# A change to a kernel

A Trainium2 kernel in raw Bass. Each change is traced through the code before it is run; then its result is given, and at the end why.

## The inputs

From the reference program:

~~~python
kernel_name = 'mk_conv_attn_hybrid_d2_conv_nhwc256_r4_418cd7'
~~~

The reference program's inputs, by name, type and shape:

~~~text
x: float32 [32, 56, 56, 64]
L0_conv_kernel: float32 [3, 3, 64, 64]
L1_attn_Wk: float32 [64, 64]
L1_attn_bk: float32 [64]
L1_attn_Wq: float32 [64, 64]
L1_attn_bq: float32 [64]
L1_attn_Wv: float32 [64, 64]
L1_attn_bv: float32 [64]
L1_attn_Wr: float32 [64, 64]
L1_attn_br: float32 [64]
L1_ffn_Wg: float32 [64, 8]
L1_ffn_bg: float32 [8]
L1_ffn_W1: float32 [8, 64, 256]
L1_ffn_b1: float32 [8, 256]
L1_ffn_W2: float32 [8, 256, 64]
L1_ffn_b2: float32 [8, 64]
~~~

## The kernel

This version passes the check below. Parts that the changes do not touch are left out, as marked.

~~~python
from contextlib import ExitStack
import concourse.bass as bass
from concourse import mybir
F32 = mybir.dt.float32
F32R = mybir.dt.float32r
ALU = mybir.AluOpType
ACT = mybir.ActivationFunctionType
AX = mybir.AxisListType
IMAGES, HW, C = 32, 56, 64
PAIRS = IMAGES // 2
TOKENS = HW * HW
J = TOKENS // 64
NB = 7
JB = J // NB
BL = JB * 64
ROWS = HW // NB
TQ, TR = 112, 28
LC = 112
CH = BL // LC
NCH = NB * CH
PADW, PADH = HW + 2, HW + 1
E, HID = 8, 256
NQ = E * HID // 128
HB = 4
EPS = 1e-5
CONV_EPS = 0.001
GROUPS = 64 // 8
NEG = -3.0e38
JG = ((0, 4), (4, 7))
def plan():
    steps = []
    def at(slot, name, *args, behind=0):
        steps.append((round(slot, 3), len(steps), name, args, behind))
    for s in range(NB * NQ):
        b, q = divmod(s, NQ)
        at(s, "ffn", b, q, behind=1)
        if q % 2 == 1:
            at(s, "y", b, q // 2, behind=1)
        if q == 0 and b >= 1:
            at(s + 4.4, "fin", b - 1, behind=1)
    last = NB * NQ
    at(last, "start")
    at(last + .1, "start_wb")
    at(last + .3, "fin", NB - 1, behind=1)
    def second(b, s, behind=0):
        at(s, "ln_a", 1, b, behind=behind)
# ... lines 47 to 72 left out
    for b in range(NB):
# ... lines 74 to 79 left out
        at(s + 2.8, "ln_c", 0, b)
        k, qv0, qv1, qs = (4.1, 4.6, 5.2, 6.3) if b < NB - 1 else (4.1, 4.8, 4.85, 4.9)
        at(s + k, "k", b)
        at(s + qv0, "qv", b, 0)
# ... lines 84 to 96 left out
    for b, s in enumerate((75, 81, 87, 93, 19, 23, 27)):
        second(b, s, behind=int(b >= FIRST_BEHIND))
    for b, s in enumerate((91, 97, 97, 98, 98, 102, 113)):
        at(s, "res", b)
    steps.sort(key=lambda x: (x[0], x[1]))
    return [(name, args, behind) for _, _, name, args, behind in steps]
FIRST_BEHIND = 4
SCHEDULE = plan()
PRE_KINDS = ("tx", "gs", "cv", "yt", "k", "qv", "qb", "kt", "ctx", "m", "out", "xf", "lg", "wt", "fin")
FILLS = [(s[0],) + s[1] for s in SCHEDULE if s[0] in PRE_KINDS]
BEHIND = {(s[0],) + s[1]: s[2] for s in SCHEDULE if s[0] in PRE_KINDS}
FILLS_FIRST = [f for f in FILLS if not BEHIND[f]]
FILLS_LAST = [f for f in FILLS if BEHIND[f]]
assert len(FILLS) % 2 == 0 and len(FILLS_FIRST) % 2 == 0
def build_program(nc, x, conv, Wk, bk, Wq, bq, Wv, bv, Wr, br, Wg, bg, W1, b1, W2, b2, out):
    ctx = ExitStack()
    with ctx:
        def sb(name, shape, dt=F32):
            return ctx.enter_context(nc.sbuf_tensor(name, shape, dt))
        def sem(name):
            return ctx.enter_context(nc.semaphore(name))
# ... lines 118 to 121 left out
        QT = pad_qv[:, 0:NCH * 128].rearrange("p (h k) -> p h k", k=128)
        VT = pad_qv[:, NCH * 128:].rearrange("p (h k) -> p h k", k=128)
        conv_y = sb("conv_y", [128, TOKENS])
        keys = sb("keys", [128, TOKENS])
        ln_x = sb("ln_x", [128, 2, JB, C])
        ln_sq = sb("ln_sq", [128, JB, C])
        ln_s = sb("ln_s", [128, 2, 5, JB])
        Q = sb("Q", [128, 2, BL])
# ... lines 130 to 138 left out
        acc = sb("acc", [128, 2, JB, 64])
        out_sb = sb("out_sb", [128, 2, JB, C])
        W1hi = sb("W1hi", [128, E * HID], F32R)
        W1lo = sb("W1lo", [128, E * HID], F32R)
        W2s = sb("W2s", [128, NQ, C])
        Wg2 = sb("Wg2", [128, 2, E], F32R)
        conv_w = sb("conv_w", [128, 6, C])
        WT4 = sb("WT4", [128, 4, 128])
        sel = sb("sel", [128, E, 128], F32R)
        ident = sb("ident", [128, 128])
        head_mask = sb("head_mask", [128, 128])
        pair_mean = sb("pair_mean", [128, 128])
        pair_diff = sb("pair_diff", [128, 128])
        ctx_m = sb("ctx_m", [128, 128])
        mix = ctx_m
        bqv = sb("bqv", [LC, 256])
        bkr = sb("bkr", [128, 2])
        b1T = sb("b1T", [128, NQ])
        b2T = sb("b2T", [128, E])
        bg_sb = sb("bg_sb", [128, E])
        rev = sb("rev", [128, E])
        bns = sb("bns", [128, 2, NB, 6])
        gn = sb("gn", [128, 20])
        mhalf = sb("mhalf", [128, JB])
        euler = sb("euler", [128, JB])
        kst = sb("kst", [128, NB])
        kred = sb("kred", [128, 3])
        lg = sb("lg", [128, 5, JB, E])
        gs7 = sb("gs7", [128, 9, JB])
        w32 = sb("w32", [128, 2, JB, 32])
        w1_raw = keys[:, 0:E * HID]
        sel_raw = conv_y[:, 0:E * 128].rearrange("p (e m) -> p e m", e=E)
        w_raw = conv_y[:, E * 128:E * 128 + 512].rearrange("p (w m) -> p w m", w=4)
        conv_raw = conv_y[:, 1536:1536 + 384].rearrange("p (w m) -> p w m", w=6)
        conv_abs = conv_y[:, 1920:1920 + 384].rearrange("p (w m) -> p w m", w=6)
        wg_raw = conv_y[:, 2304:2304 + E]
        KT = raw_kt
        psum = ctx.enter_context(nc.psum_tensor("psum", [128, 8, 512], F32))
        PRE0, YBS, FB = 4, (3, 6), 7
        def sems(names):
            return {name: sem(name) for name in names.split()}
        S = sems("weights_loaded consts_pool consts_dve weights_t x_loaded0 x_loaded1 raw_loaded00 raw_loaded01 raw_loaded10 raw_loaded11 "
                 "pre_full0 pre_full1 pre_free0 pre_free1 wb_full wb_free "
                 "h_full h_ready h_used y_free acc_added out_stored0 out_stored1 res_copied "
                 "gn_dve gn_pool ln_dve ln_pool ln_act hi_dve hl_pool qs_dve kmax_dve exp_act qmul_pool "
                 "gate_dve lg_dve gate_pool")
        PER = dict(x_loaded0=16, x_loaded1=16, raw_loaded00=32, raw_loaded01=32, raw_loaded10=32, raw_loaded11=32,
                   wb_full=NB * E, wb_free=NB * E,
                   h_full=2 * NB * NQ, h_ready=2 * NB * NQ, h_used=NB * NQ, y_free=NB * E,
                   acc_added=NB * (E - 1), out_stored0=16 * 4, out_stored1=16 * 3, res_copied=NB,
                   gn_dve=12, gn_pool=1, ln_dve=2 * NB * 5, ln_pool=2 * NB, ln_act=2 * NB, hi_dve=NB, hl_pool=NB,
                   qs_dve=4 * NB, kmax_dve=2, exp_act=2, qmul_pool=NB,
                   gate_dve=20 * NB, lg_dve=NB, gate_pool=NB)
        def at(name, n, c):
            value = n * PER[name] + max(c, 0)
            return S[name], max(value, 0) if isinstance(value, int) else value
        def place(n, fill):
            turn = n + BEHIND[fill]
            before = len(FILLS_FIRST) // 2 + (turn - 1) * (len(FILLS) // 2)
            fills = FILLS
            if isinstance(turn, int) and turn <= 0:
                before, fills = 0, FILLS_FIRST
            elif isinstance(turn, int) and turn == PAIRS:
                fills = FILLS_LAST
            k = fills.index(fill)
            return k % 2, before + k // 2
        def bank_of(n, *fill):
            return psum[:, PRE0 + place(n, fill)[0], :]
        def filled(n, *fill):
            if isinstance(n, int) and n < 0:
                return S["pre_full0"], 0
            bank, before = place(n, fill)
            return S[f"pre_full{bank}"], before + 1
        def empty(n, *fill):
            bank, before = place(n, fill)
            return S[f"pre_free{bank}"], before
        def emptied(n, *fill):
            if isinstance(n, int) and n < 0:
                return S["pre_free0"], 0
            bank, before = place(n, fill)
            return S[f"pre_free{bank}"], before + 1
        def drained(n, *fills, by=None):
            last = {}
            for fill in sorted(fills, key=FILLS.index):
                bank, before = place(n, fill)
                last[bank] = before + 1
            return [(S[f"pre_free{bank}"], value) for bank, value in last.items()
                    if by is None or place(n, by)[0] != bank]
        def latest(kind, n, steps):
            last = {}
            for offset, fill in sorted(steps, key=lambda s: (s[0] + BEHIND[s[1]], FILLS.index(s[1]))):
                if not (isinstance(n, int) and n + offset < 0):
                    bank, before = place(n + offset, fill)
                    last[bank] = before + 1
            return [(S[f"{kind}{bank}"], value) for bank, value in last.items()]
        def all_filled(n, *steps):
            return latest("pre_full", n, steps)
        def all_drained(n, *steps):
            return latest("pre_free", n, steps)
        def pre_free(n, fill):
            return S[f"pre_free{place(n, fill)[0]}"]
        xp = x.rearrange("(n i) h w c -> n i (h w c)", i=2)
        op = out.rearrange("(n i) h w c -> n i (h w c)", i=2)
        def turns(eng, pre, ffn):
            def turn(n, front, back):
                for name, args, behind in SCHEDULE:
                    if (behind and back) or (not behind and front):
                        step = ffn if name in ("ffn", "y", "start", "start_wb") else pre
                        if step is not None:
                            step(n - behind, name, *args)
            turn(0, True, False)
            turn(1, True, True)
            with eng.Fori(2, PAIRS) as n:
                turn(n, True, True)
            turn(PAIRS, False, True)
        block = ctx.enter_context(nc.Block())
        @block.sync
        def _(sp):
            def row(n):
                return n if isinstance(n, int) else bass.ds(n, 1)
            def pre(n, name, *a):
                if name == "tx" and a == (0, 0):
                    if isinstance(n, int) and n == 0:
                        sp.wait_ge(S["consts_dve"], 1)
                    sp.wait_ge(*filled(n - 1, "ctx"))
                    load_raw_at(n, 0, 0)
                    load_raw_at(n, 0, 1)
                if name == "gs":
                    sp.wait_ge(*at("res_copied", n - 1, NB))
                    load_tok_at(n, 0, 0, JB * FIRST_BEHIND)
                if name == "cv" and a == (NB - 1,):
                    sp.wait_ge(*at("ln_dve", n, 0))
                    load_tok_at(n, 1, JB * FIRST_BEHIND, J)
                if name == "raw_free":
                    sp.wait_ge(*filled(n, "tx", 0, 3 if a[1] == 0 else 6))
                    load_raw_at(n, 1, a[1])
                if name == "fin":
                    b = a[0]
                    sp.wait_ge(*emptied(n, "fin", b))
                    dst = op[row(n)]
                    if not isinstance(n, int):
                        dst = dst.rearrange("o i m -> (o i) m")
                    dst = dst.rearrange("i (p j c) -> (i p) j c", p=64, c=C)
                    sp.dma_start(dst[:, JB * b:JB * b + JB, :], out_sb[:, b % 2, :, :]).then_inc(S[f"out_stored{b % 2}"], 16)
            def load_raw_at(n, i, part):
                src = xp[row(n), i]
                if not isinstance(n, int):
                    src = src.rearrange("o m -> (o m)")
                r = slice(16 * part, min(16 * part + 16, TR))
                body = src.rearrange("(q r c) -> q r c", q=TQ, r=TR)
                loaded = S[f"raw_loaded{i}{part}"]
                sp.dma_start(raw_kt[0:TQ, r, 64:128], body[:, r]).then_inc(loaded, 16)
                sp.dma_start(raw_kt[2:TQ, r, 0:64], body[0:TQ - 2, r]).then_inc(loaded, 16)
            def load_tok_at(n, part, j0, j1):
                src = xp[row(n)]
                if not isinstance(n, int):
                    src = src.rearrange("o i m -> (o i) m")
                src = src.rearrange("i (p j c) -> (i p) j c", p=64, c=C)
                sp.dma_start(x_tok[:, j0:j1, :], src[:, j0:j1, :]) \
                    .then_inc(S[f"x_loaded{part}"], 16)
            turns(sp, pre, None)
            sp.wait_ge(*at("out_stored0", PAIRS, 0))
            sp.wait_ge(*at("out_stored1", PAIRS, 0))
        @block.gpsimd
        def _(pool):
            count = 0
            def const(ins):
                nonlocal count
                count += 1
                ins.then_inc(S["consts_pool"], 1)
                pool.wait_ge(S["consts_pool"], count)
            const(pool.memset(ident[:, :], 0.0))
            const(pool.affine_select(out=ident[:, :], in_=ident[:, :], compare_op=ALU.not_equal, fill=1.0,
                                     base=0, pattern=[[-1, 128]], channel_multiplier=1))
            const(pool.memset(head_mask[:, :], 1.0))
            hm = head_mask[:, :].rearrange("p (g k) -> p g k", k=GROUPS)
            const(pool.affine_select(out=hm, in_=hm, compare_op=ALU.is_ge, fill=0.0, base=0,
                                     pattern=[[-GROUPS, 16], [0, GROUPS]], channel_multiplier=1))
            const(pool.affine_select(out=hm, in_=hm, compare_op=ALU.is_ge, fill=0.0, base=GROUPS - 1,
                                     pattern=[[GROUPS, 16], [0, GROUPS]], channel_multiplier=-1))
            const(pool.memset(pair_mean[:, :], 0.0))
            const(pool.memset(pair_diff[:, :], 0.0))
            for m, signs in ((pair_mean, (0.5, 0.5)), (pair_diff, (0.5, -0.5))):
                for half in range(2):
                    for u in range(2):
                        v = m[64:128, 64 * half:64 * half + 64].rearrange("p (g u) -> p g u", u=2)
                        const(pool.affine_select(out=v, in_=v, compare_op=ALU.not_equal, fill=signs[u], base=-u,
                                                 pattern=[[-2, 32], [0, 2]], channel_multiplier=1))
            pool.wait_ge(S["consts_dve"], 2)
            for i in range(2):
                for part in range(2):
                    v = sel_raw[64 * i:64 * i + 64, :, 64 * i:64 * i + 64]
                    const(pool.affine_select(out=v, in_=v, compare_op=ALU.not_equal, fill=1.0, base=-E * part,
                                             pattern=[[-1, E], [0, 64]], channel_multiplier=1))
            assert count == POOL_CONSTS
            def ln_at(layer, b):
                return layer * NB + b
            def pre(n, name, *a):
                if name == "gs_end":
                    pool.wait_ge(*at("gn_dve", n, 6))
                    pool.tensor_tensor(gn[:, 14:16], gn[:, 12:14], mhalf[:, 0:2], ALU.pow).then_inc(S["gn_pool"], 1)
                elif name == "ln_b":
                    k = ln_at(*a)
                    pool.wait_ge(*at("ln_dve", n, 5 * k + 4))
                    pool.tensor_tensor(ln_s[:, k % 2, 4, :], ln_s[:, k % 2, 3, :], mhalf[:, :], ALU.pow) \
                        .then_inc(S["ln_pool"], 1)
                elif name == "hl":
                    b = a[0]
                    k = ln_at(1, b)
                    pool.wait_ge(*at("hi_dve", n, b + 1))
                    pool.tensor_tensor(xhl[:, b % 2, :, 1, :].bitcast(F32R), ln_x[:, k % 2, :, :],
                                       xhl[:, b % 2, :, 0, :], ALU.subtract).then_inc(S["hl_pool"], 1)
                elif name == "qn":
                    b = a[0]
                    pool.wait_ge(*at("qs_dve", n, 2 * NB + 2 * b + 2))
                    q = QT[0:LC, CH * b:CH * b + CH, :].rearrange("p c (g k) -> p (c g) k", k=GROUPS)
                    pool.tensor_tensor(q, q, q_sum[:, b % 2, :].unsqueeze(2).to_broadcast(
                        [LC, CH * 16, GROUPS]), ALU.mult).then_inc(S["qmul_pool"], 1)
                elif name == "gate_b":
                    b = a[0]
                    pool.wait_ge(*at("gate_dve", n, 20 * b + 12))
                    pool.tensor_tensor(gs7[:, 5, :], euler[:, :], gs7[:, 4, :], ALU.pow).then_inc(S["gate_pool"], 1)
            def ffn(n, name, *a):
                if name == "y" and a[1] >= 1:
                    b, e = a
                    pool.wait_ge(*at("y_free", n, b * E + e + 1))
                    pool.wait_ge(*at("acc_added", n, b * (E - 1) + e - 1))
                    s = acc[:, b % 2, :, :].rearrange("p j c -> p (j c)")
                    pool.tensor_tensor(s, s, y_tmp[:, e % 2, :], ALU.add).then_inc(S["acc_added"], 1)
            turns(pool, pre, ffn)
        @block.scalar
        def _(act):
            loads = 0
            def load(dst, src):
                nonlocal loads
                act.dma_start(dst, src, allow_slow_non_contiguous=True).then_inc(S["weights_loaded"], 16)
                loads += 1
            act.wait_ge(S["consts_dve"], 2)
            for i in range(2):
                h = slice(64 * i, 64 * i + 64)
                for w, mat in enumerate((Wq, Wv, Wk, Wr)):
                    load(w_raw[h, w, h], mat)
                load(w1_raw[h, :].rearrange("d (e h) -> d e h", e=E), W1.rearrange("e d h -> d e h"))
                load(wg_raw[h, :], Wg)
                load(bkr[h, 0:1], bk.rearrange("(c o) -> c o", o=1))
                load(bkr[h, 1:2], br.rearrange("(c o) -> c o", o=1))
                load(b2T[h, :], b2.rearrange("e c -> c e"))
                load(bqv[:, h], bq.unsqueeze(0).to_broadcast([LC, 64]))
                load(bqv[:, 128 + 64 * i:192 + 64 * i], bv.unsqueeze(0).to_broadcast([LC, 64]))
                load(conv_raw[h, 0:3, :], conv[i].rearrange("x ci co -> ci x co"))
            load(conv_raw[64:128, 3:6, :], conv[2].rearrange("x ci co -> ci x co"))
            load(W2s[:, :, :], W2.rearrange("e (k p) c -> p (e k) c", p=128))
            load(b1T[:, :], b1.rearrange("e (k p) -> p (e k)", p=128))
            load(bg_sb[:, :], bg.unsqueeze(0).to_broadcast([128, E]))
            assert loads == WEIGHT_LOADS
            def pre(n, name, *a):
# ... lines 395 to 399 left out
                elif name == "tx":
                    i, g = a
                    src = bank_of(n, name, *a)
                    used = [(-1, ("qb", NB - 1)), (-1, ("ctx",))] if a == (0, 0) else []
                    for full in all_filled(n, (0, fill), *used):
                        act.wait_ge(*full)
                    dst = xpad[:, i, 0:HW, 1:1 + HW].rearrange("p r (h q) -> p r h q", h=2)[:, :, :, 4 * g:4 * g + 4]
                    act.copy(dst, src[:, 0:448].rearrange("p (k r h) -> p r h k", k=4, h=2)) \
                        .then_inc(pre_free(n, (name,) + a), 1)
                elif name == "cv":
                    b = a[0]
                    src = bank_of(n, name, b)
                    used = [(-1, ("yt", NB - 1, 1))] if b == 0 else []
                    for full in all_filled(n, (0, fill), *used):
                        act.wait_ge(*full)
                    act.activation(conv_y[:, BL * b:BL * b + BL], src[:, 0:BL], ACT.Relu) \
                        .then_inc(pre_free(n, (name,) + a), 1)
                elif name == "qb":
                    b = a[0]
                    for full in all_filled(n, (0, fill), *([(0, ("out", b - 2))] if b >= 2 else [])):
                        act.wait_ge(*full)
                    src = bank_of(n, name, b)
# ... lines 422 to 437 left out
            def wb(n, b, e):
                act.wait_ge(*at("wb_full", n, b * E + e + 1))
                act.wait_ge(*at("y_free", n, b * E + e - 1))
                act.copy(wb_sb[:, e % 2, :], psum[:, FB, 0:BL]).then_inc(S["wb_free"], 1)
            def gelu(n, s):
                if isinstance(n, int) and n == 0 and s == 0:
                    act.wait_ge(S["weights_loaded"], 16 * WEIGHT_LOADS)
                act.wait_ge(*at("h_used", n, s + 1 - HB))
                for i in range(2):
                    k = 2 * s + i
                    act.wait_ge(*at("h_full", n, k + 1))
                    act.activation(h_sb[:, s % HB, i, :], psum[:, k % 3, 0:BL], ACT.Gelu,
                                   bias=b1T[:, s % NQ:s % NQ + 1]).then_inc(S["h_ready"], 1)
            def ffn(n, name, *a):
# ... lines 452 to 455 left out
                if name == "ffn":
                    b, q = a
                    s = b * NQ + q
                    if s + 1 < NB * NQ:
                        gelu(n, s + 1)
                    if q % 2 == 0 and (b, q // 2) != (NB - 1, E - 1):
                        x = b * E + q // 2 + 1
                        wb(n, x // E, x % E)
            turns(act, pre, ffn)
        @block.tensor
        def _(pe):
            pe.wait_ge(S["consts_pool"], POOL_CONSTS)
            def prepare_weights():
                pe.wait_ge(S["weights_loaded"], 16 * WEIGHT_LOADS)
                for w in range(4):
                    ins = pe.transpose(psum[:, 0, 128 * w:128 * w + 128], w_raw[:, w, :], ident[:, :])
                ins.then_inc(S["weights_t"], 1)
                pe.wait_ge(S["consts_dve"], DVE_CONSTS)
            def pre(n, name, *a):
                if name not in PRE_KINDS:
                    return
                if name == "gs" and isinstance(n, int) and n == 0:
                    prepare_weights()
                dst, full = bank_of(n, name, *a), S[f"pre_full{place(n, (name,) + a)[0]}"]
                pe.wait_ge(*empty(n, name, *a))
                if name == "tx":
# ... lines 482 to 484 left out
                    for r in range(4):
                        ins = pe.transpose(dst[:, TQ * r:TQ * r + TQ], raw_kt[0:TQ, 4 * g + r, :],
                                           ident[0:TQ, 0:TQ])
                elif name == "gs":
                    pe.wait_ge(*at("gn_dve", n, 4))
                    pe.matmul(dst[:, 0:4], pair_mean[:, :], gn[:, 0:4], start=True, stop=True)
                    ins = pe.matmul(dst[:, 4:8], pair_diff[:, :], gn[:, 0:4], start=True, stop=True)
                elif name == "cv":
                    b = a[0]
                    last_row = min(ROWS * b + ROWS, HW - 1)
                    pe.wait_ge(*at("gn_dve", n, 9 + last_row // 14))
                    for t in range(6):
                        r0, dx = ROWS * b + t // 3, t % 3
                        for i in range(2):
                            ins = pe.matmul(dst[64 * i:64 * i + 64, 0:BL], conv_w[:, t, :],
                                            xpad[:, i, r0:r0 + ROWS, dx:dx + HW], start=(t == 0), stop=(t == 5))
                elif name == "yt":
# ... lines 502 to 505 left out
                    for j in range(*JG[g]):
                        o = 128 * (j - JG[g][0])
                        if o == 0:
                            ins = pe.matmul(dst[0:64, o:o + 128], cols[:, JB * b + j, :], ident[:, :],
                                            start=True, stop=True)
                        else:
                            ins = pe.transpose(dst[0:64, o:o + 128], cols[:, JB * b + j, :], ident[:, :])
                elif name == "k":
                    b = a[0]
                    pe.wait_ge(*at("ln_dve", n, 5 * b + 5))
                    ins = pe.matmul(dst[:, 0:BL], WT4[:, 2, :], ln_x[:, b % 2, :, :].rearrange("p j c -> p (j c)"),
                                    start=True, stop=True)
                elif name == "qv":
# ... lines 519 to 521 left out
                    for c in range(2):
                        o = LC * (2 * g + c)
                        ins = pe.matmul(dst[0:LC, 256 * c:256 * c + 256], t[:, o:o + LC],
                                        WT4[:, 0:2, :].rearrange("p w m -> p (w m)"), start=True, stop=True)
                elif name == "qb":
                    b = a[0]
                    pe.wait_ge(*at("qmul_pool", n, b + 1))
                    for c in range(CH):
                        ins = pe.transpose(dst[:, LC * c:LC * c + LC], QT[0:LC, CH * b + c, :],
                                           ident[0:LC, 0:LC])
                elif name == "kt":
                    b = a[0]
                    pe.wait_ge(*at("exp_act", n, 1))
                    for c in range(CH):
                        o = BL * b + LC * c
                        ins = pe.transpose(dst[0:LC, 128 * c:128 * c + 128], keys[:, o:o + LC], ident[:, :])
                elif name == "ctx":
                    for free in drained(n, ("kt", NB - 2), ("kt", NB - 1), by=(name,) + a):
                        pe.wait_ge(*free)
                    for c in range(NCH):
                        ins = pe.matmul(dst[:, 0:128], VT[0:LC, c, :], KT[0:LC, c, :],
                                        start=(c == 0), stop=(c == NCH - 1))
                elif name == "m":
                    for free in drained(n, ("ctx",), by=(name,) + a):
                        pe.wait_ge(*free)
                    ins = pe.matmul(dst[:, 0:128], ctx_m[:, :], WT4[:, 3, :], start=True, stop=True)
                elif name == "out":
                    b = a[0]
                    for free in drained(n, ("m",), ("qb", b), by=(name,) + a):
                        pe.wait_ge(*free)
                    ins = pe.matmul(dst[:, 0:BL], mix[:, :], Q[:, b % 2, :], start=True, stop=True)
                elif name == "xf":
                    b, g = a
                    pe.wait_ge(*at("hl_pool", n, b + 1))
                    for j in range(*JG[g]):
                        o = 128 * (j - JG[g][0])
                        ins = pe.transpose(dst[:, o:o + 128], xhl[:, b % 2, j, :, :].rearrange("p a c -> p (a c)"),
                                           ident[:, :])
                elif name == "lg":
# ... lines 561 to 566 left out
                elif name == "wt":
                    b, g = a
                    pe.wait_ge(*at("gate_dve", n, 20 * b + 20))
                    for j in range(*JG[g]):
                        o = 128 * (j - JG[g][0])
                        ins = pe.transpose(dst[0:32, o:o + 128], w32[:, b % 2, j, :], ident[:, :])
                elif name == "fin":
                    b = a[0]
                    pe.wait_ge(*at("acc_added", n, (E - 1) * (b + 1)))
                    sums = acc[:, b % 2, :, :].rearrange("p j t -> p (j t)")
                    for j in range(0, JB, 2):
# ... lines 578 to 594 left out
            def wb(n, b, e):
                pe.wait_ge(*at("wb_free", n, b * E + e))
                if e == 0:
                    for free in drained(n, ("wt", b, 0), ("wt", b, 1)):
                        pe.wait_ge(*free)
                pe.matmul(psum[:, FB, 0:BL], sel[:, e, :], wT[:, JB * b:JB * b + JB, :], start=True, stop=True) \
                    .then_inc(S["wb_full"], 1)
# ... lines 602 to 623 left out
        def _(dve):
            count = 0
            def const(ins, hold=True):
                nonlocal count
                count += 1
                ins.then_inc(S["consts_dve"], 1)
                if hold:
                    dve.wait_ge(S["consts_dve"], count)
# ... lines 632 to 638 left out
            const(dve.memset(wT[:, :, :].bitcast(F32), 0.0))
            dve.wait_ge(S["consts_pool"], POOL_CONSTS)
            const(dve.tensor_copy(sel[:, :, :], sel_raw))
            def prepare_weights():
# ... lines 643 to 661 left out
                def done(ins):
                    ins.then_inc(S["ln_dve"], 1)
# ... lines 664 to 688 left out
            def gate(n, name, b):
                steps = {"gate_a": 0, "gate_b": 5, "gate_c": 12, "gate_d": 18}[name]
                def done(ins):
                    nonlocal steps
                    steps += 1
                    ins.then_inc(S["gate_dve"], 1)
                    dve.wait_ge(*at("gate_dve", n, 20 * b + steps))
                def each(k):
                    return gs7[:, k, :].unsqueeze(2).to_broadcast([128, JB, E])
# ... lines 698 to 707 left out
                elif name == "gate_b":
                    done(dve.scalar_tensor_tensor(rest, one, NEG, logits, ALU.mult, ALU.add))
                    done(dve.tensor_reduce(gs7[:, 2, :], rest, AX.X, ALU.max))
                    done(dve.tensor_tensor(t, rest, each(2), ALU.is_equal))
# ... lines 712 to 715 left out
                elif name == "gate_c":
                    dve.wait_ge(*at("gate_pool", n, b + 1))
                    done(dve.tensor_scalar(gs7[:, 6, :], gs7[:, 5, :], 1.0, None, ALU.add))
                    done(dve.reciprocal(gs7[:, 7, :], gs7[:, 6, :]))
                    done(dve.tensor_tensor(gs7[:, 8, :], gs7[:, 5, :], gs7[:, 7, :], ALU.mult))
                    done(dve.tensor_tensor(one, one, each(7), ALU.mult))
                    done(dve.tensor_tensor(two, two, each(8), ALU.mult))
                    done(dve.tensor_tensor(t, one, two, ALU.add))
                else:
                    if b >= 2:
                        dve.wait_ge(*filled(n, "wt", b - 2, 1))
                    else:
                        dve.wait_ge(*filled(n - 1, "wt", 6 - b, 1))
                    hi = w32[:, b % 2, :, 0:E]
                    done(dve.tensor_copy(hi.bitcast(F32R), t))
                    done(dve.tensor_tensor(w32[:, b % 2, :, E:2 * E].bitcast(F32R), t, hi, ALU.subtract))
            def pre(n, name, *a):
                if name == "gs" and isinstance(n, int) and n == 0:
                    prepare_weights()
                if name in ("ln_a", "ln_b", "ln_c"):
# ... lines 736 to 741 left out
                if name == "stats":
# ... lines 743 to 745 left out
                    if k < 3:
                        for r in range(3 * k, min(3 * k + 3, NB)):
                            ins = dve.bn_stats(bns[:, i, r, :], xpad[:, i, ROWS * r:ROWS * r + ROWS, 1:1 + HW])
                        if k == 2:
                            ins.then_inc(S["gn_dve"], 1)
                    else:
                        dve.memset(xpad[:, i, :, 0:1], 0.0)
                        dve.memset(xpad[:, i, :, PADW - 1:PADW], 0.0)
# ... lines 754 to 761 left out
                elif name == "gs_end":
                    dve.wait_ge(*emptied(n, "gs"))
                    means = gn[:, 4:8].rearrange("p (i s) -> p i s", s=2)
                    diffs = gn[:, 8:12].rearrange("p (i s) -> p i s", s=2)
                    v = gn[:, 12:14]
                    dve.tensor_tensor(v, diffs[:, :, 0], diffs[:, :, 0], ALU.mult).then_inc(S["gn_dve"], 1)
                    dve.wait_ge(*at("gn_dve", n, 5))
                    dve.scalar_tensor_tensor(v, v, EPS, means[:, :, 1], ALU.add, ALU.add).then_inc(S["gn_dve"], 1)
                elif name == "norm":
                    if a[0] == 0:
# ... lines 772 to 775 left out
                    for i in range(2):
                        part = xpad[:, i, 14 * a[0]:14 * a[0] + 14, 1:1 + HW]
                        ins = dve.tensor_scalar(part, part, gn[:, 14 + i:15 + i], gn[:, 16 + i:17 + i],
                                                ALU.mult, ALU.add)
                    ins.then_inc(S["gn_dve"], 1)
                    if a[0] == 0:
                        dve.wait_ge(*at("gn_dve", n, 8))
                        dve.memset(xpad[0:64, :, 0:1, 1:1 + HW], 0.0).then_inc(S["gn_dve"], 1)
                elif name == "yt":
# ... lines 785 to 787 left out
                    src = bank_of(n, name, b, g)
                    if g == 0 and b in (0, FIRST_BEHIND):
                        dve.wait_ge(*at(f"x_loaded{int(b > 0)}", n, 16))
                    for i in range(2):
                        h = slice(64 * i, 64 * i + 64)
                        t = x_tok[h, JB * b + j0:JB * b + j1, :]
                        part = src[0:64, 0:128 * (j1 - j0)].rearrange("p (j m) -> p j m", m=128)[:, :, h]
                        ins = dve.tensor_tensor(t, part, t, ALU.add)
                    ins.then_inc(pre_free(n, fill), 1)
                elif name == "k":
                    b = a[0]
                    dve.wait_ge(*filled(n, name, b))
                    src = bank_of(n, name, b)
                    dve.tensor_scalar(keys[:, BL * b:BL * b + BL], src[:, 0:BL], bkr[:, 0:1], None,
                                      ALU.add, ALU.max, accum_out=kst[:, b:b + 1]).then_inc(pre_free(n, fill), 1)
                elif name == "qv":
                    b, g = a
# ... lines 805 to 809 left out
                    dve.tensor_tensor(QT[0:LC, c0:c0 + 2, :], part[:, :, 0, :],
                                      bias[:, 0, :].unsqueeze(1).to_broadcast([LC, 2, 128]), ALU.add)
                    dve.tensor_tensor(VT[0:LC, c0:c0 + 2, :], part[:, :, 1, :],
                                      bias[:, 1, :].unsqueeze(1).to_broadcast([LC, 2, 128]), ALU.add) \
                        .then_inc(pre_free(n, fill), 1)
                elif name == "qs":
# ... lines 816 to 820 left out
                    dve.wait_ge(*at("qs_dve", n, 2 * b + 1))
                    dve.tensor_tensor(q, q, q_max[:, :].unsqueeze(2).to_broadcast([LC, CH * 16, GROUPS]),
                                      ALU.subtract).then_inc(S["qs_dve"], 1)
                elif name == "hl":
# ... lines 825 to 827 left out
                    if b >= 2:
                        dve.wait_ge(*filled(n, "xf", b - 2, 1))
                    else:
                        dve.wait_ge(*filled(n - 1, "xf", 6, 1))
                    dve.tensor_copy(xhl[:, b % 2, :, 0, :].bitcast(F32R), ln_x[:, k % 2, :, :]) \
                        .then_inc(S["hi_dve"], 1)
                elif name == "res":
                    b = a[0]
                    for free in all_drained(n, (-1, ("fin", b)), (0, ("out", b))):
                        dve.wait_ge(*free)
                    js = slice(JB * b, JB * b + JB)
                    dve.tensor_copy(res[:, js, :], x_tok[:, js, :]).then_inc(S["res_copied"], 1)
                elif name == "kmax":
                    for free in drained(n, ("k", NB - 2), ("k", NB - 1)):
# ... lines 842 to 850 left out
                elif name == "qn":
# ... lines 852 to 854 left out
                    q = QT[0:LC, CH * b:CH * b + CH, :].rearrange("p c (g k) -> p (c g) k", k=GROUPS)
                    dve.tensor_reduce(q_sum[:, b % 2, :], q, AX.X, ALU.add).then_inc(S["qs_dve"], 1)
                    dve.wait_ge(*at("qs_dve", n, 2 * NB + 2 * b + 1))
                    dve.reciprocal(q_sum[:, b % 2, :], q_sum[:, b % 2, :]).then_inc(S["qs_dve"], 1)
# ... lines 859 to 865 left out
                elif name == "m":
                    dve.wait_ge(*filled(n, name))
                    src = bank_of(n, name)
                    dve.wait_ge(*at("kmax_dve", n, 2))
                    dve.tensor_scalar(mix[:, :], src[:, 0:128], kred[:, 2:3], None, ALU.mult).then_inc(pre_free(n, fill), 1)
                elif name == "out":
                    b = a[0]
                    dve.wait_ge(*filled(n, name, b))
                    src = bank_of(n, name, b)
                    t = x_tok[:, JB * b:JB * b + JB, :].rearrange("p j c -> p (j c)")
                    dve.scalar_tensor_tensor(t, src[:, 0:BL], bkr[:, 1:2], t, ALU.add, ALU.add) \
                        .then_inc(pre_free(n, fill), 1)
                elif name == "lg":
                    b = a[0]
                    dve.wait_ge(*filled(n, name, b))
                    src = bank_of(n, name, b)
                    both = src[:, 0:2 * JB * E].rearrange("p (j a e) -> p j a e", a=2, e=E)
                    dve.tensor_tensor(lg[:, 4, :, :], both[:, :, 0, :],
                                      bg_sb[:, :].unsqueeze(1).to_broadcast([128, JB, E]), ALU.add) \
                        .then_inc(S["lg_dve"], 1)
                    dve.wait_ge(*at("lg_dve", n, b + 1))
                    dve.tensor_tensor(lg[:, 0, :, :], both[:, :, 1, :], lg[:, 4, :, :], ALU.add) \
                        .then_inc(pre_free(n, fill), 1)
                elif name == "wt":
                    b, g = a
                    j0, j1 = JG[g]
                    dve.wait_ge(*filled(n, name, b, g))
                    src = bank_of(n, name, b, g)
                    dve.wait_ge(*at("wb_full", n - 1, E * (b + 1)))
                    for i in range(2):
                        h = slice(64 * i, 64 * i + 64)
                        part = src[0:32, 0:128 * (j1 - j0)].rearrange("p (j m) -> p j m", m=128)[:, :, h]
                        ins = dve.tensor_copy(wT[64 * i:64 * i + 32, JB * b + j0:JB * b + j1, :], part)
                    ins.then_inc(pre_free(n, fill), 1)
                elif name == "fin":
                    b = a[0]
                    dve.wait_ge(*filled(n, name, b))
                    src = bank_of(n, name, b)
                    dve.wait_ge(*at("res_copied", n, b + 1))
                    dve.wait_ge(*at(f"out_stored{b % 2}", n, 16 * (b // 2)))
                    for i in range(2):
                        h = slice(64 * i, 64 * i + 64)
                        for odd in range(2):
                            part = src[64 * odd:64 * odd + 64, :].rearrange("p (j m) -> p j m", m=128)
                            ins = dve.tensor_tensor(out_sb[h, b % 2, odd:JB:2, :],
                                                    part[:, 0:(JB + 1 - odd) // 2, h],
                                                    res[h, JB * b + odd:JB * b + JB:2, :], ALU.add)
                    ins.then_inc(pre_free(n, fill), 1)
            def ffn(n, name, *a):
                if name == "y":
                    b, e = a
                    dve.wait_ge(*at("h_used", n, NQ * b + 2 * e + 2))
                    dve.wait_ge(*at("wb_free", n, b * E + e + 1))
                    if e == 0:
                        if b >= 2:
                            dve.wait_ge(*filled(n, "fin", b - 2))
                        else:
                            dve.wait_ge(*filled(n - 1, "fin", NB - 1 - b))
                        dst = acc[:, b % 2, :, :].rearrange("p j c -> p (j c)")
                    else:
                        prev = (E - 1) * b + e - 2 if e >= 3 else (E - 1) * b
                        dve.wait_ge(*at("acc_added", n, prev))
                        dst = y_tmp[:, e % 2, :]
                    dve.scalar_tensor_tensor(dst, psum[:, YBS[e % 2], 0:BL], b2T[:, e:e + 1], wb_sb[:, e % 2, :],
                                             ALU.add, ALU.mult).then_inc(S["y_free"], 1)
            turns(dve, pre, ffn)
WEIGHT_LOADS = 2 * 12 + 4
POOL_CONSTS = 5 + 2 + 8 + 4
DVE_CONSTS = 6 + E + 1 + 4 + 6 + 1
_INS = ['x', 'L0_conv_kernel', 'L1_attn_Wk', 'L1_attn_bk', 'L1_attn_Wq', 'L1_attn_bq', 'L1_attn_Wv', 'L1_attn_bv',
        'L1_attn_Wr', 'L1_attn_br', 'L1_ffn_Wg', 'L1_ffn_bg', 'L1_ffn_W1', 'L1_ffn_b1', 'L1_ffn_W2', 'L1_ffn_b2']
def kernel(**inputs):
    import numpy as np
    import concourse.bacc as bacc
    from concourse import mybir as mb
    from concourse.bass_utils import run_bass_kernel_spmd
    nc = bacc.Bacc("TRN2", target_bir_lowering=False, num_devices=1)
    arrays, args = {}, []
    for name in _INS:
        a = np.ascontiguousarray(inputs[name])
        arrays[f"in_{name}"] = a
        args.append(nc.dram_tensor(f"in_{name}", a.shape, mb.dt.from_np(a.dtype), kind="ExternalInput").ap())
    args.append(nc.dram_tensor("out_0", (IMAGES, HW, HW, C), mb.dt.float32, kind="ExternalOutput").ap())
    build_program(nc, *args)
    r = run_bass_kernel_spmd(nc, [arrays], core_ids=[0])
    return r.results[0]["out_0"]
~~~

## The check

Each version is built for the chip and then run in the instruction-level simulator with its race detector on. The run must end, and the outputs must be finite and agree with the reference within bounds. A version can fail by a data race, a semaphore race, a deadlock, NaN or inf, wrong values, a read of memory that it has not written, or a refusal by the build. The simulator fills memory that was never written with NaN and refuses most reads of bytes that still belong to an earlier tile.

## Change 1, to the kernel above

~~~diff
--- before.py
+++ after.py
@@ -166,6 +166,8 @@
         lg = sb("lg", [128, 5, JB, E])
         gs7 = sb("gs7", [128, 9, JB])
         w32 = sb("w32", [128, 2, JB, 32])
+        row_of = sb("row_of", [128, J], mybir.dt.uint32)
+        row_step = sb("row_step", [128, 1], mybir.dt.uint32)
         w1_raw = keys[:, 0:E * HID]
         sel_raw = conv_y[:, 0:E * 128].rearrange("p (e m) -> p e m", e=E)
         w_raw = conv_y[:, E * 128:E * 128 + 512].rearrange("p (w m) -> p w m", w=4)
@@ -181,11 +183,11 @@
                  "pre_full0 pre_full1 pre_free0 pre_free1 wb_full wb_free "
                  "h_full h_ready h_used y_free acc_added out_stored0 out_stored1 res_copied "
                  "gn_dve gn_pool ln_dve ln_pool ln_act hi_dve hl_pool qs_dve kmax_dve exp_act qmul_pool "
-                 "gate_dve lg_dve gate_pool")
+                 "gate_dve lg_dve gate_pool idx_pool idx_read stores_begun")
         PER = dict(x_loaded0=16, x_loaded1=16, raw_loaded00=32, raw_loaded01=32, raw_loaded10=32, raw_loaded11=32,
                    wb_full=NB * E, wb_free=NB * E,
                    h_full=2 * NB * NQ, h_ready=2 * NB * NQ, h_used=NB * NQ, y_free=NB * E,
-                   acc_added=NB * (E - 1), out_stored0=16 * 4, out_stored1=16 * 3, res_copied=NB,
+                   acc_added=NB * (E - 1), out_stored0=16 * 4 * JB, out_stored1=16 * 3 * JB, idx_pool=1, idx_read=1, res_copied=NB,
                    gn_dve=12, gn_pool=1, ln_dve=2 * NB * 5, ln_pool=2 * NB, ln_act=2 * NB, hi_dve=NB, hl_pool=NB,
                    qs_dve=4 * NB, kmax_dve=2, exp_act=2, qmul_pool=NB,
                    gate_dve=20 * NB, lg_dve=NB, gate_pool=NB)
@@ -238,7 +240,7 @@
         def pre_free(n, fill):
             return S[f"pre_free{place(n, fill)[0]}"]
         xp = x.rearrange("(n i) h w c -> n i (h w c)", i=2)
-        op = out.rearrange("(n i) h w c -> n i (h w c)", i=2)
+        out_rows = out.rearrange("n h w c -> (n h w) c")
         def turns(eng, pre, ffn):
             def turn(n, front, back):
                 for name, args, behind in SCHEDULE:
@@ -272,14 +274,6 @@
                 if name == "raw_free":
                     sp.wait_ge(*filled(n, "tx", 0, 3 if a[1] == 0 else 6))
                     load_raw_at(n, 1, a[1])
-                if name == "fin":
-                    b = a[0]
-                    sp.wait_ge(*emptied(n, "fin", b))
-                    dst = op[row(n)]
-                    if not isinstance(n, int):
-                        dst = dst.rearrange("o i m -> (o i) m")
-                    dst = dst.rearrange("i (p j c) -> (i p) j c", p=64, c=C)
-                    sp.dma_start(dst[:, JB * b:JB * b + JB, :], out_sb[:, b % 2, :, :]).then_inc(S[f"out_stored{b % 2}"], 16)
             def load_raw_at(n, i, part):
                 src = xp[row(n), i]
                 if not isinstance(n, int):
@@ -330,6 +324,8 @@
                     v = sel_raw[64 * i:64 * i + 64, :, 64 * i:64 * i + 64]
                     const(pool.affine_select(out=v, in_=v, compare_op=ALU.not_equal, fill=1.0, base=-E * part,
                                              pattern=[[-1, E], [0, 64]], channel_multiplier=1))
+            const(pool.iota(row_of[:, :], [[1, J]], base=0, channel_multiplier=J))
+            const(pool.iota(row_step[:, :], [[0, 1]], base=2 * TOKENS, channel_multiplier=0))
             assert count == POOL_CONSTS
             def ln_at(layer, b):
                 return layer * NB + b
@@ -354,6 +350,22 @@
                     q = QT[0:LC, CH * b:CH * b + CH, :].rearrange("p c (g k) -> p (c g) k", k=GROUPS)
                     pool.tensor_tensor(q, q, q_sum[:, b % 2, :].unsqueeze(2).to_broadcast(
                         [LC, CH * 16, GROUPS]), ALU.mult).then_inc(S["qmul_pool"], 1)
+                elif name == "fin":
+                    b = a[0]
+                    if b == 0:
+                        pool.wait_ge(*at("idx_pool", n, 0))
+                    pool.wait_ge(*emptied(n, "fin", b))
+                    pool.sem_inc(S["stores_begun"], 1)
+                    for j in range(JB):
+                        last = b == NB - 1 and j == JB - 1
+                        pool.indirect_dma_start(
+                            out_rows, bass.IndirectOffsetOnAxis(ap=row_of[:, JB * b + j:JB * b + j + 1], axis=0),
+                            out_sb[:, b % 2, j, :], None, engine_sem=S["idx_read"] if last else None) \
+                            .then_inc(S[f"out_stored{b % 2}"], 16)
+                    if b == NB - 1:
+                        pool.wait_ge(*at("idx_read", n, 1))
+                        pool.tensor_tensor(row_of[:, :], row_of[:, :], row_step[:, :].to_broadcast([128, J]), ALU.add) \
+                            .then_inc(S["idx_pool"], 1)
                 elif name == "gate_b":
                     b = a[0]
                     pool.wait_ge(*at("gate_dve", n, 20 * b + 12))
@@ -902,7 +914,7 @@
                     dve.wait_ge(*filled(n, name, b))
                     src = bank_of(n, name, b)
                     dve.wait_ge(*at("res_copied", n, b + 1))
-                    dve.wait_ge(*at(f"out_stored{b % 2}", n, 16 * (b // 2)))
+                    dve.wait_ge(*at(f"out_stored{b % 2}", n, 16 * JB * (b // 2)))
                     for i in range(2):
                         h = slice(64 * i, 64 * i + 64)
                         for odd in range(2):
@@ -930,7 +942,7 @@
                                              ALU.add, ALU.mult).then_inc(S["y_free"], 1)
             turns(dve, pre, ffn)
 WEIGHT_LOADS = 2 * 12 + 4
-POOL_CONSTS = 5 + 2 + 8 + 4
+POOL_CONSTS = 5 + 2 + 8 + 4 + 2
 DVE_CONSTS = 6 + E + 1 + 4 + 6 + 1
 _INS = ['x', 'L0_conv_kernel', 'L1_attn_Wk', 'L1_attn_bk', 'L1_attn_Wq', 'L1_attn_bq', 'L1_attn_Wv', 'L1_attn_bv',
         'L1_attn_Wr', 'L1_attn_br', 'L1_ffn_Wg', 'L1_ffn_bg', 'L1_ffn_W1', 'L1_ffn_b1', 'L1_ffn_W2', 'L1_ffn_b2']
~~~

### Trace

1. The hunks in order.
 - Two new SBUF tensors, `row_of` [128, 49] uint32 and `row_step` [128, 1] uint32.
 - Three new semaphores, `idx_pool`, `idx_read` and `stores_begun`.
 - `PER`: `out_stored0` goes from 64 to 448 and `out_stored1` from 48 to 336 per pair. `idx_pool` and `idx_read` are 1 per pair.
 - `op` is replaced by `out_rows`, a [100352, 64] view of `out`.
 - SP loses its `fin` branch: one wait and one store.
 - Pool gains two `iota` constants.
 - Pool gains a `fin` branch: 7 indirect stores per block, then an in-place add on `row_of` after block 6.
 - The DVE `fin` wait scales by JB.
 - `POOL_CONSTS` goes from 19 to 21.

2. Space. The growth is 200 bytes per partition before padding. Some allocations fall in lines left out, so no total can be formed. Three semaphores join a list of a few dozen; the Trainium skill gives 256 per core.

3. Constants. Pool's `const` calls: ident 2, head mask 3, two memsets, eight `affine_select` for pair_mean and pair_diff, four for sel. That makes 19, and the two iotas make 21, equal to `5 + 2 + 8 + 4 + 2`. Each `const` waits for its own count, so both index tensors are written before Pool continues. PE and DVE wait on `POOL_CONSTS` through the same name. The iotas wait on nothing new, so no start-up cycle is added.

4. Do the indices name the right rows? The removed view maps partition `i*64+p` and column j to image token `p*49+j` of image `2n+i`. The flat row is `n*6272 + i*3136 + p*49 + j`. As 3136 = 64*49, this is `n*6272 + partition*49 + j`.
 - `iota(row_of, [[1, J]], base=0, channel_multiplier=J)` gives `partition*49 + j` for pair 0.
 - `row_step` is `2 * TOKENS` = 6272.
 - Pair 0, partition 127, j=48 gives 6271. Pair 15 adds 94080, giving 100351, the last row of 100352.
 - Block b uses column `JB * b + j`, with source `out_sb[:, b % 2, j, :]`, [128, 64]. Each index moves one 64-float row.

 Values and bounds agree.

5. Is the index add exact and legal? The inputs and the output are all uint32 in SBUF on Pool. The skill's GPSIMD page calls a 32-bit integer add there exact when all dtypes agree. The broadcast of `row_step` has step 0 along the free axis. It is exact here even through fp32, since values stay below 2^24.

6. First trips of Pool `fin`. `fin` has behind=1, so turn 0 omits it and turn 1 runs it with n=0.
 - b=0: `at("idx_pool", 0, 0)` is 0 and passes. `emptied(0, "fin", 0)` waits for the DVE increment on the last of its four adds, so the `out_sb` bytes are written. Seven scatters each add 16 to `out_stored0`, reaching 112.
 - b=1: `out_stored1` reaches 112.
 - b=2, DVE side: the wait is `16*7*1` = 112 on `out_stored0`, exactly the full sum of block 0.
 - b=6: DVE waits for 336, the sum over blocks 0, 2 and 4. Pool then brings it to 448.
 - Pair 1, b=0: DVE waits for 448. b=1 waits for 336 on `out_stored1`, blocks 1, 3 and 5.

7. Several DMAs share one semaphore: can early increments from a later DMA fill a count? The DMA page warns of exactly this for a partial threshold. Here block b's stores start only after DVE's `fin` b, which lies behind the wait. Every DMA issued on that semaphore by then is counted in the threshold, so only complete landing satisfies it. At the end SP waits for 7168 and 5376, which are 16*448 and 16*336, again the totals. The question closes at the value of the threshold.

8. Is `row_of` overwritten while scatters still read it? Block 6, j=6 carries `engine_sem=S["idx_read"]`, and Pool waits for `n + 1` before the add. The other 48 scatters have no such increment. Each Q7 core takes Pool instructions in order, by the skill's GPSIMD page, so the last scatter's engine completion places the earlier index reads before it. What exactly `engine_sem` counts is not printed; its name and PER of 1 fit one engine increment once the offsets are read. A DMA that still held the offsets would be a hazard here, but the printed code does not show that.

9. Does the next pair read updated indices? The add increments `idx_pool`, and b=0 of pair n waits for n. For n=1 that is 1, after one add. For n=15 it is 15. This wait also covers the caution on cores reading partitions that a different core wrote. In the loop, n is a register expression and `at` adds 0 or 1 to it, as with other symbolic waits.

10. Could Pool's new blocking wait form a cycle? Pool at `fin` b waits for DVE `fin` b, which waits for PE `fin` b, which waits for `acc_added` at `7*(b+1)` in that pair. Pool's `y` for (b, 7) is at slot 16b+15; `fin` b is at 16(b+1)+4.4, or at 112.3 for the last block. Pool has therefore issued that add already. Other printed DVE waits on Pool (`gate_c` on `gate_b`, the y path on `acc_added`) point back in the same sorted schedule. ACT's look-ahead in `ffn` waits on DVE and PE, not on a later Pool step. The `ffn`, `plan` and PE lines left out cannot be checked, but no printed wait points forward to Pool.

11. What did the removed SP wait also hold back? SP may now run ahead of `fin`. Its `tx` load waits for `filled(n - 1, "ctx")`, its first token load for `res_copied`, its second for all of the previous pair's `ln_dve`, and `raw_free` for the `tx` fill. Each protects its own buffer; no SP load touches `out_sb`.

12. New operands. The scatter is issued from Pool, which the skill names as the engine for indirect DMA, and source and destination are both fp32. Row indices within one DMA are unique, 49 apart. Different DMAs write different columns j, so no DRAM byte is written twice. A detector that took the whole of `out_rows` as each scatter's footprint would see overlaps, but the actual addresses are disjoint. `stores_begun` is incremented and never waited on, and orders nothing that is needed.

13. Forecast. No printed line yields a certain fault: rows, thresholds and constant counts agree with hand values. The riskiest new access is the in-place add on `row_of`, closed by `pool.wait_ge(*at("idx_read", n, 1))`. Next is the set of unordered scatters into `out`, closed by their distinct rows. What remains is how the tool treats `engine_sem` and indirect footprints. The version is expected to pass.

Verdict before the run: it passes the check (chance of passing: 70 in 100).

### Result

The version failed with a data race.

~~~text
RaceCondition: Single-core race (core 0)
WRITE(row_of) without proper synchronization with prior op READ(row_of) that updates out_stored1 to 240, but this WRITE only waited on out_stored1 >= 224.
Prior Instruction I-591 :  PL DMACopy out=[dt.float32@out_0_set:[[64, 100352], [1, 64]]] in=[dt.float32@out_sb_set+448:[[896, 128], [1, 64]], dt.uint32@row_of_set+35:[[49, 128], [1, 1]], R[Pool_last_index_589]] queue=qPoolDynamic mode=Copy oob_is_err=True cce_op=AluOpType.bypass single_packet=False ant_dge_precooked=False  update:S[out_stored1]+=16
Current Instruction I-654 :  PL TensorTensor wait:S[idx_read]>=1 out=[dt.uint32@row_of_set:[[49, 128], [1, 49]]] in=[dt.uint32@row_of_set:[[49, 128], [1, 49]], dt.uint32@row_step_set:[[1, 128], [0, 49]]] op=AluOpType.add  update:S[idx_pool]++1
~~~

## Trying a fix

The message says that Pool's `ALU.add` writes `row_of` while I-591 may still read it as offsets. Column 35 is `JB * 5 + 0`, so I-591 is the first scatter of block 5. Blocks 1 and 3 bring `out_stored1` to 14*16 = 224, and I-591 takes it to 240. DVE's `fin` 5 waited for only 224; Pool inherits that. `idx_read` is an engine increment on one scatter, block 6 column 6, not a completion count, and the added line `pool.wait_ge(*at("idx_read", n, 1))` does not order I-591's read before the add. Block 6 has the same gap on `out_stored0`: 336 is inherited, 448 is the total. A repair must order all 49 offset reads before the add. Waiting there for both pair totals does so; an engine increment on every scatter would rest on unprinted meaning.

~~~diff
--- before.py
+++ after.py
@@ -365,4 +365,6 @@
                     if b == NB - 1:
                         pool.wait_ge(*at("idx_read", n, 1))
+                        pool.wait_ge(*at("out_stored0", n, 16 * 4 * JB))
+                        pool.wait_ge(*at("out_stored1", n, 16 * 3 * JB))
                         pool.tensor_tensor(row_of[:, :], row_of[:, :], row_step[:, :].to_broadcast([128, J]), ALU.add) \
                             .then_inc(S["idx_pool"], 1)
~~~

For pair n the waits reach 448*(n+1) and 336*(n+1), the exact sums of all scatters issued on each semaphore, so no offset read is open at the add. The next increments are issued by Pool after these waits. All counted scatters are already issued, so no cycle arises, and no space is added. What remains is a second fault the race hid, such as overlapping footprints in `out_rows` or trouble in the register loop; passing is likely. Chance of passing: 84 in 100.

The patched version passed the check.

The pass confirms that, for the checker, every read of `row_of` is now ordered before the add; the patched version was not run on a chip. The two waits remove the reported race. They hold Pool until the data of blocks 5 and 6 has landed, not only until the offsets are read, so that overlap is given up. The older `idx_read` wait stays beside them, and no run tested either new wait alone or an engine increment on every scatter.

## Why change 1 failed

The deciding rule comes from the message: for the checker, a DMA's read of its offsets ends with that DMA's own completion count, and an engine increment on another DMA does not stand for it. Before the change SP's plain stores had no index operand, and no `row_of` existed to be rewritten. Whether a chip would be harmed is unclear: the kernel's code does not show what `engine_sem` counts, and no version was run on a chip.

The trace in hindsight. Step 8 went wrong: "the last scatter's engine completion places the earlier index reads before it". It let one increment on the last DMA vouch for 48 earlier ones, from the GPSIMD page's account of how a core takes Pool instructions. The Trainium skill's DMA page gives the completion semaphore as the ordering an author has between DMAs. The step named the danger, "A DMA that still held the offsets would be a hazard", and then closed it because the printed code did not show it.

The gap could be counted by carrying step 6 on to the add and comparing what Pool knows on each `out_stored` semaphore with what it has issued. The counts that Pool inherits, 336 and 224 in pair 0, cover the 35 scatters of blocks 0 to 4 and leave those of blocks 5 and 6 uncovered. Step 7 made that comparison for the shared thresholds, and it was not repeated for `row_of`. Step 13 named the right access, then took the `idx_read` wait as its close. The row indices of step 4 and the thresholds of steps 6 and 7 hold.

To carry over. When a change rewrites an index buffer used by indirect DMAs, compare the completion counts known before the rewrite with the full counts of every DMA that reads it; one engine increment on the last DMA was not accepted for the earlier ones here.
